# A change to a kernel

A Trainium2 kernel in raw Bass. Each change is traced through the code before it is run; then its result is given, and at the end why.

## The inputs

From the reference program:

~~~python
kernel_name = 'mk_flamingo_gated_d4_seqx_r8_9209a3'
~~~

The reference program's inputs, by name, type and shape:

~~~text
x: float32 [32, 128, 128]
ctx_768: float32 [32, 128, 96]
mask_BxS2_bk0: bool [32, 128]
g_xattn: float32 [4]
g_ffn: float32 [4]
L0_xattn_Wv: float32 [64, 128]
L0_xattn_bv: float32 [64]
L0_xattn_Wt: float32 [64, 96]
L0_xattn_bt: float32 [64]
L0_ffn_phi: float32 [128, 64, 32]
L0_ffn_W: float32 [64, 128, 128]
L0_ffn_b: float32 [64, 128]
L1_xattn_Wq: float32 [128, 128]
L1_xattn_bq: float32 [128]
L1_xattn_Wk: float32 [96, 128]
L1_xattn_bk: float32 [128]
L1_xattn_Wv: float32 [96, 128]
L1_xattn_bv: float32 [128]
L1_xattn_W1: float32 [128, 256]
L1_xattn_b1: float32 [256]
L1_xattn_W2: float32 [256, 128]
L1_xattn_b2: float32 [128]
L1_ffn_classifier_weight: float32 [40, 128]
L1_ffn_e_score_correction_bias: float32 [40]
L1_ffn_gate_up_proj: float32 [40, 128, 128]
L1_ffn_down_proj: float32 [32, 128, 64]
L2_xattn_ln_x_g: float32 [96]
L2_xattn_ln_x_b: float32 [96]
L2_xattn_ln_l_g: float32 [128]
L2_xattn_ln_l_b: float32 [128]
L2_xattn_qn_g: float32 [64]
L2_xattn_kn_g: float32 [64]
L2_xattn_Wq: float32 [128, 128]
L2_xattn_Wkv: float32 [256, 96]
L2_xattn_Wlkv: float32 [256, 128]
L2_xattn_Wo: float32 [128, 128]
L2_xattn_bo: float32 [128]
L2_ffn_gate_w: float32 [8, 128]
L2_ffn_w1: float32 [8, 128, 128]
L2_ffn_b1: float32 [8, 128]
L2_ffn_w2: float32 [8, 128, 128]
L2_ffn_b2: float32 [8, 128]
L3_xattn_w_q: float32 [128, 1024]
L3_xattn_w_kv: float32 [96, 2048]
L3_xattn_w_out: float32 [1024, 128]
L3_xattn_b_out: float32 [128]
L3_ffn_w_router: float32 [128]
L3_ffn_w_block: float32 [128, 128]
~~~

## The kernel

This version passes the check below. Parts that the changes do not touch are left out, as marked.

~~~python
from contextlib import ExitStack
import numpy as np
import concourse.bass as bass
from concourse import mybir
F32 = mybir.dt.float32
ALU = mybir.AluOpType
ACT = mybir.ActivationFunctionType
AX = mybir.AxisListType
B, S, D, C = 32, 128, 128, 96
G = 4
GROUPS = B // G
PAIRS = GROUPS // 2
N = G * S
# ... lines 14 to 20 left out
        self.X = self.sbuf("x_resident", [S, B, D])
        self.ident = self.sbuf("ident", [128, 128])
        self.ones = self.sbuf("ones", [128, 128])
# ... lines 24 to 40 left out
    def sem(self, ctx, name):
        handle = self.nc.alloc_semaphore(name)
        self.layer_semaphores.append(handle)
        return handle
# ... lines 45 to 57 left out
    def turn(i, first=False, last=False):
        body(place(i, 0), None if first else place(i - 1, 1), place(i, 1), None if last else place(i + 1, 0))
        body(place(i, 1), place(i, 0), None if last else place(i + 1, 0), None if last else place(i + 1, 1))
    turn(0, first=True)
# ... lines 62 to 67 left out
class Norm:
    def __init__(self, core, ctx, layer, bank, width=D, slots=2, source=None):
        self.core, self.nc, self.bank, self.width = core, core.nc, bank, width
# ... lines 71 to 78 left out
        sem = lambda name: core.sem(ctx, f"{layer}_{name}")
# ... lines 80 to 92 left out
    def gpsimd_rstd(self, pool, i, s, it):
        core = self.core
        pool.wait_ge(self.mv_done, it + 1)
        self.nc.gpsimd.tensor_tensor(self.veps[:, s, :], self.mv[:, s, :, 1], core.eps[:, 0:G],
                                     ALU.add).then_inc(self.veps_done, 1)
# ... lines 98 to 120 left out
class Bias:
    def __init__(self, core, ctx, layer, row, gate):
        self.core, self.nc, self.row, self.gate = core, core.nc, row, gate
# ... lines 124 to 130 left out
    def gpsimd_add(self, pool, at, normalised):
# ... lines 132 to 134 left out
        self.nc.gpsimd.tensor_tensor(x, x, self.gated[:, :].unsqueeze(1).to_broadcast([S, G, D]),
                                     ALU.add).then_inc(self.added, 1)
# ... lines 137 to 145 left out
def setup(core, x, gates):
    nc, X = core.nc, core.X
    with ExitStack() as ctx:
        raw = core.sbuf("raw_gates", [128, 8], ctx=ctx)
        landed, made = core.sem(ctx, "inputs_landed"), core.sem(ctx, "constants_made")
        with nc.Block() as block:
            @block.sync
            def _(sp):
                sp.dma_start(raw[:, :], gates).then_inc(landed, 16)
                x_rows, first = x.rearrange("b s d -> s b d"), 2 * G
                sp.dma_start(X[:, 0:first, :], x_rows[:, 0:first, :]).then_inc(core.x_landed[0], 16)
                sp.dma_start(X[:, first:, :], x_rows[:, first:, :]).then_inc(core.x_landed[1], 16)
# ... lines 158 to 170 left out
def layer0_cosine(core, ctxT, wvT, bv, wtT, bt, ahead):
    nc, H, EPS = core.nc, 64, 1e-8
    with ExitStack() as ctx:
        sb = lambda name, shape: core.sbuf("c0_" + name, shape, ctx=ctx)
        sem = lambda name: core.sem(ctx, "c0_" + name)
        bank = [core.psum(ctx, f"c0_bank{k}", [128, 512]) for k in range(8)]
# ... lines 177 to 190 left out
        with nc.Block() as block:
# ... lines 192 to 207 left out
            def _(dve):
# ... lines 209 to 212 left out
                def group(at, before, after, after2):
# ... lines 214 to 233 left out
                    nc.vector.scalar_tensor_tensor(
                        out=x, in0=cosine[:, s, :].rearrange("p (j d) -> p j d", j=G), scalar=core.gates[:, 0:1],
                        in1=x, op0=ALU.mult, op1=ALU.add).then_inc(updated, 1)
# ... lines 237 to 291 left out
def layer2_attention(core, ctxT, wq, bq, wk, bk, wv, bv_rows, w1, b1, w2, b2_row, head_mask, ahead):
    nc, HEADS, DH, FF = core.nc, 16, 8, 2 * D
    QUADS, SUB = 4, 4
    STEP = 40
    with ExitStack() as ctx:
        sb = lambda name, shape: core.sbuf("a1_" + name, shape, ctx=ctx)
        sem = lambda name: core.sem(ctx, "a1_" + name)
        score_bank = core.psum(ctx, "a1_score_bank", [128, 2048])
# ... lines 300 to 309 left out
        qT, kT = sb("qT", [D, 2, N]), sb("kT", [D, 2, N])
        km = sb("k_masked", [D, 2, SUB, G, S])
        v, ones = sb("v_spread", [S, 2, G, HEADS, STEP]), sb("ones_spread", [S, SUB, STEP])
        negmax = sb("negmax", [S, 2, HEADS])
# ... lines 314 to 319 left out
        k_ready, q_ready, v_ready, masked = sem("k_ready"), sem("q_ready"), sem("v_ready"), sem("k_masked")
        scored, maxed, shifts, exps = sem("scored"), sem("maxed"), sem("shifts"), sem("exps")
        flips, copies, weighed, keeps = sem("flips"), sem("copies"), sem("weighed"), sem("outputs_kept")
# ... lines 323 to 331 left out
        with nc.Block() as block:
# ... lines 333 to 344 left out
            def _(pool):
                pool.sem_inc(normalised, 2)
                nc.gpsimd.memset(ones[:, :, :], 0.0).then_inc(spread, 1)
# ... lines 348 to 350 left out
                nc.gpsimd.memset(ones[:, :, 0:DH], 1.0).then_inc(spread, 1)
                pool.wait_ge(weights, LOADED)
                def mask_keys(at):
                    i, s, it = at
                    settled(pool, k_ready, it + 1, passed)
                    for k in range(SUB):
                        nc.gpsimd.tensor_scalar(km[:, s, k, :, :], kT[:, s, :].rearrange("p (b n) -> p b n", b=G),
                                                mask[:, k:k + 1], None, ALU.mult).then_inc(masked, 1)
# ... lines 359 to 377 left out
            def _(dve):
# ... lines 379 to 385 left out
                def bias_values(at, ps):
                    i, s, it = at
                    dve.wait_ge(v_projected, it + 1)
                    nc.vector.tensor_tensor(
                        v[:, s, :, :, 0:DH], ps[:, :].rearrange("p (b h e) -> p b h e", b=G, h=HEADS),
                        bv_s[:, :].rearrange("p (h e) -> p h e", h=HEADS).unsqueeze(1).to_broadcast([S, G, HEADS, DH]),
                        ALU.add).then_inc(v_ready, 1)
                def shift(at, b):
                    n, u = at[2] * G + b, b % 2
                    dve.wait_ge(scored, n + 1)
                    for h in range(2):
                        nc.vector.tensor_reduce(negmax[:, u, 8 * h:8 * h + 8], half_scores(h), AX.X, ALU.max,
                                                negate=True).then_inc(maxed, 1)
                    dve.wait_ge(flips, n * QUADS + QUADS)
                    for h in range(2):
                        dve.wait_ge(maxed, n * 2 + h + 1)
                        nc.vector.tensor_tensor(probs[:, u, 8 * h:8 * h + 8], half_scores(h),
                                                negmax[:, u, 8 * h:8 * h + 8].unsqueeze(2).to_broadcast([S, 8, S]),
                                                ALU.add).then_inc(shifts, 1)
# ... lines 405 to 407 left out
                def update(at):
# ... lines 409 to 412 left out
                    nc.vector.scalar_tensor_tensor(
                        out=x, in0=work_bank[:, :].rearrange("p (j d) -> p j d", j=G), scalar=core.gates[:, 1:2],
                        in1=x, op0=ALU.mult, op1=ALU.add).then_inc(updated, 1)
                for k in range(SUB):
                    dve.wait_ge(k_ready, 1)
                    nc.vector.tensor_scalar(km[:, 0, k, :, :], kT[:, 0, :].rearrange("p (b n) -> p b n", b=G),
                                            mask[:, k:k + 1], None, ALU.mult).then_inc(masked, 1)
# ... lines 420 to 441 left out
            def _(act):
# ... lines 443 to 445 left out
                def bias_keys(at, ps):
                    act.wait_ge(k_projected, at[2] + 1)
                    nc.scalar.activation(kT[:, at[1], :], ps[:, :], ACT.Identity, bias=bk_s[:, 0:1]).then_inc(k_ready, 1)
                def bias_queries(at, ps):
                    act.wait_ge(q_projected, at[2] + 1)
                    nc.scalar.activation(qT[:, at[1], :], ps[:, :], ACT.Identity, bias=bq_s[:, 0:1]).then_inc(q_ready, 1)
                def exponentiate(at, b):
                    for h in range(2):
                        act.wait_ge(shifts, (at[2] * G + b) * 2 + h + 3)
                        e = probs[:, b % 2, 8 * h:8 * h + 8]
                        nc.scalar.activation(e, e, ACT.Exp, scale=DH ** -0.5).then_inc(exps, 1)
                def copy_turned(at, b, q):
                    n = at[2] * G + b
                    act.wait_ge(weighed, n + 1)
                    act.wait_ge(flips, n * QUADS + q + 1 + 2 * QUADS)
# ... lines 461 to 507 left out
            def _(pe):
                pe.sem_inc(flips, 2 * QUADS)
# ... lines 510 to 524 left out
                def scores(at, b):
                    i, s, it = at
                    if b == 0:
                        pe.wait_ge(q_ready, it + 1)
                        pe.wait_ge(masked, it * SUB + SUB)
# ... lines 530 to 534 left out
                    last.then_inc(scored, 1)
                def turn(at, b, q):
                    n = at[2] * G + b
                    pe.wait_ge(copies, n * QUADS + q + 1)
                    pe.wait_ge(exps, n * 2 + q // 2 + 1)
# ... lines 540 to 542 left out
                    last.then_inc(flips, 1)
                def weigh(at, b):
# ... lines 545 to 552 left out
                    for part in range(2):
                        for k in range(SUB):
                            for r in range(QUADS):
                                first = SUB * STEP * r + 32 * k
# ... lines 557 to 626 left out
def layer6_attention(core, ctxT, held):
    nc, HEADS, DH = core.nc, 16, 64
    TILES = HEADS * DH // 128
    PROJECTIONS = 3 * TILES
    with ExitStack() as ctx:
        sb = lambda name, shape: core.sbuf("a3_" + name, shape, ctx=ctx)
        sem = lambda name: core.sem(ctx, "a3_" + name)
        score_bank = core.psum(ctx, "a3_score_bank", [128, 1024])
# ... lines 635 to 642 left out
        qT, kT = sb("qT", [128, 2, TILES, N]), sb("kT", [128, 2, TILES, N])
        v = sb("v", [S, 2, G, HEADS * DH])
        negmax, sums, rsums = sb("negmax", [S, 2, 8]), sb("sums", [S, 2, 8]), sb("rsums", [S, 2, 8])
# ... lines 646 to 651 left out
        scored, maxed, shifts, exps = sem("scored"), sem("maxed"), sem("shifts"), sem("exps")
        summed, inverted, normalised = sem("summed"), sem("inverted"), sem("normalised")
        flips, copies, weighed, oT_ready = sem("flips"), sem("copies"), sem("weighed"), sem("oT_ready")
# ... lines 655 to 658 left out
        def projection_out(s, n):
            if n < 2 * TILES:
                return (qT, kT)[n % 2][:, s, n // 2, :]
# ... lines 662 to 665 left out
        with nc.Block() as block:
# ... lines 667 to 679 left out
            def _(pool):
# ... lines 681 to 683 left out
                def normalise(at, p):
                    n, u = at[2] * PAIRED + p, p % 2
                    pool.wait_ge(inverted, n + 1)
                    nc.gpsimd.tensor_tensor(probs[:, u], probs[:, u],
                                            rsums[:, u, :].unsqueeze(2).to_broadcast([S, 8, S]),
# ... lines 689 to 703 left out
            def _(dve):
# ... lines 705 to 713 left out
                def shift(at, p):
                    n, u = at[2] * PAIRED + p, p % 2
                    scores = score_bank[:, :].rearrange("p (h k) -> p h k", h=8)
                    dve.wait_ge(scored, n + 1)
                    nc.vector.tensor_reduce(negmax[:, u, :], scores, AX.X, ALU.max, negate=True).then_inc(maxed, 1)
                    dve.wait_ge(flips, n + 1)
                    dve.wait_ge(maxed, n + 1)
                    nc.vector.tensor_tensor(probs[:, u], scores, negmax[:, u, :].unsqueeze(2).to_broadcast([S, 8, S]),
                                            ALU.add).then_inc(shifts, 1)
                def total(at, p):
                    n, u = at[2] * PAIRED + p, p % 2
                    dve.wait_ge(exps, n + 1)
                    nc.vector.tensor_reduce(sums[:, u, :], probs[:, u], AX.X, ALU.add).then_inc(summed, 1)
# ... lines 727 to 729 left out
                def update(at, b):
# ... lines 731 to 734 left out
                    nc.vector.scalar_tensor_tensor(out=x, in0=mix_bank[:, 0:D], scalar=core.gates[:, 3:4],
                                                   in1=x, op0=ALU.mult, op1=ALU.add).then_inc(updated, 1)
                for n in range(1, PROJECTIONS, 2):
                    empty_start(n)
                shift(FIRST, 0)
                shift(FIRST, 1)
                total(FIRST, 0)
                shift(FIRST, 2)
                total(FIRST, 1)
                def group(at, before, after, after2):
                    for p in range(PAIRED):
# ... lines 746 to 749 left out
                        if pair:
                            shift(*pair)
# ... lines 752 to 762 left out
            def _(act):
# ... lines 764 to 774 left out
                def exponentiate(at, p):
                    n, u = at[2] * PAIRED + p, p % 2
                    act.wait_ge(shifts, n + 2)
                    nc.scalar.activation(probs[:, u], probs[:, u], ACT.Exp, scale=DH ** -0.5).then_inc(exps, 1)
                def copy_turned(at, p):
                    n, u = at[2] * PAIRED + p, p % 2
                    act.wait_ge(weighed, n + 1)
                    act.wait_ge(flips, n + 3)
# ... lines 783 to 815 left out
            def _(pe):
                pe.sem_inc(flips, 2)
# ... lines 818 to 835 left out
                def scores(at, p):
# ... lines 837 to 839 left out
                    for k in range(4):
                        for r in range(2):
                            rows, tokens = slice(64 * r, 64 * r + 64), slice(b * S, (b + 1) * S)
                            last = nc.tensor.matmul(score_bank[:, (4 * r + k) * S:(4 * r + k + 1) * S],
                                                    qT[rows, s, 4 * j + k, tokens], kT[rows, s, 4 * j + k, tokens],
                                                    start=True, stop=True)
                    last.then_inc(scored, 1)
                def turn(at, p):
# ... lines 848 to 852 left out
                    last.then_inc(flips, 1)
                def weigh(at, p):
# ... lines 855 to 858 left out
                    for k in range(4):
                        for r in range(2):
                            h = 8 * j + 2 * k + r
                            last = nc.tensor.matmul(out_bank[64 * r:64 * r + 64, k * S:(k + 1) * S],
                                                    v[:, s, b, h * DH:(h + 1) * DH], turned[:, u, 4 * r + k, :],
# ... lines 864 to 918 left out
def layer7_selected_gelu(core, w_router, w_block, out):
    nc, SELECTED = core.nc, S * 3 // 4
    ROUNDS = SELECTED // 8
    with ExitStack() as ctx:
        sb = lambda name, shape: core.sbuf("f3_" + name, shape, ctx=ctx)
        sem = lambda name: core.sem(ctx, "f3_" + name)
        bank = [core.psum(ctx, f"f3_bank{k}", [128, 512]) for k in range(8)]
# ... lines 926 to 932 left out
        weights, scored, score_kept, gelu_done, diff_done, updated = (
            sem(n) for n in ("weights", "scored", "score_kept", "gelu_done", "diff_done", "updated"))
# ... lines 935 to 938 left out
        with nc.Block() as block:
            @block.sync
            def _(sp):
                load(sp, weights, [(wr[:, :], w_router), (wb[:, :], w_block)])
                for g in range(GROUPS):
                    sp.wait_ge(finished, g + 1)
                    sp.dma_start(out_groups[:, g], core.X[:, g * G:g * G + G, :]).then_inc(stored, 16)
                sp.wait_ge(stored, 16 * GROUPS)
            @block.gpsimd
            def _(pool):
# ... lines 949 to 951 left out
                def group(at, before, after, after2):
# ... lines 953 to 957 left out
                    nc.gpsimd.tensor_tensor(x, x, gn[:, s], ALU.add).then_inc(updated, 1)
# ... lines 959 to 963 left out
            def _(dve):
                norm.vector(dve, 0, 0, 0)
                norm.vector(dve, 0, 1, 1)
                def group(at, before, after, after2):
# ... lines 968 to 970 left out
                    dve.wait_ge(scored, it + 1)
# ... lines 972 to 994 left out
                for b in range(B):
                    last = nc.vector.scalar_tensor_tensor(out=core.X[:, b, :], in0=diff[:, b, :], scalar=pick[:, b:b + 1],
                                                          in1=core.X[:, b, :], op0=ALU.mult, op1=ALU.add)
# ... lines 998 to 1000 left out
            def _(act):
                norm.scalar_copy(act, 0, 0, 0)
                norm.scalar_copy(act, 0, 1, 1)
                def group(at, before, after, after2):
# ... lines 1005 to 1008 left out
                    act.wait_ge(scored, it + 1)
# ... lines 1010 to 1015 left out
            def _(pe):
# ... lines 1017 to 1020 left out
                def group(at, before, after, after2):
# ... lines 1022 to 1028 left out
                    last.then_inc(scored, 1)
# ... lines 1030 to 1037 left out
def layer5_experts(core, gate_wT, w1T, b1, w2T, b2, ahead):
# ... lines 1039 to 1041 left out
    with ExitStack() as ctx:
        sb = lambda name, shape: core.sbuf("f2_" + name, shape, ctx=ctx)
        sem = lambda name: core.sem(ctx, "f2_" + name)
        bank = [core.psum(ctx, f"f2_bank{k}", [128, 512]) for k in range(8)]
# ... lines 1046 to 1052 left out
        negmax, shifted, exps, sums, rsums = (sb("negmax", [S, B]), sb("shifted", [S, B, E]), sb("exps", [S, B, E]),
# ... lines 1054 to 1060 left out
        weights, scored, kept, all_turned = sem("weights"), sem("scored"), sem("logits_kept"), sem("xT_kept")
# ... lines 1062 to 1067 left out
        with nc.Block() as block:
# ... lines 1069 to 1078 left out
            def _(act):
# ... lines 1080 to 1089 left out
                nc.scalar.activation(exps[:, :, :], shifted[:, :, :], ACT.Exp).then_inc(exp_done, 1)
# ... lines 1091 to 1094 left out
            def _(dve):
                norm.vector(dve, 0, 0, 0)
                norm.vector(dve, 0, 1, 1)
                def group(at, before, after, after2):
# ... lines 1099 to 1101 left out
                    dve.wait_ge(scored, it + 1)
# ... lines 1103 to 1106 left out
                wide = lambda a: a.unsqueeze(2).to_broadcast([S, B, E])
                dve.wait_ge(kept, GROUPS)
                nc.vector.tensor_reduce(negmax[:, :], logits[:, :, :], AX.X, ALU.max, negate=True).then_inc(chain, 1)
                dve.wait_ge(chain, 1)
                nc.vector.tensor_tensor(shifted[:, :, :], logits[:, :, :], wide(negmax[:, :]), ALU.add).then_inc(ready, 1)
                nc.vector.memset(cand[:, :, :], BIG).then_inc(chain, 1)
                dve.wait_ge(exp_done, 1)
                nc.vector.tensor_reduce(sums[:, :], exps[:, :, :], AX.X, ALU.add).then_inc(chain, 1)
# ... lines 1115 to 1117 left out
                nc.vector.tensor_tensor(cand[:, :, PAD:], exps[:, :, :], wide(rsums[:, :]), ALU.mult).then_inc(chain, 1)
# ... lines 1119 to 1127 left out
                nc.vector.tensor_reduce(counts[:, :], chosen[:, :, :].rearrange("p b e -> p e b"), AX.X,
                                        ALU.add).then_inc(counts_in, 1)
# ... lines 1130 to 1133 left out
                nc.vector.tensor_tensor(wk[:, :, :], w[:, :, :], keep[:, :].unsqueeze(1).to_broadcast([S, B, E]),
# ... lines 1135 to 1137 left out
                for g in range(GROUPS):
                    x = core.X[:, g * G:(g + 1) * G, :]
                    dve.wait_ge(biased, g + 1)
                    nc.vector.tensor_tensor(x, bank[4 + g % 2][:, :].rearrange("p (j d) -> p j d", j=G), x,
                                            ALU.add).then_inc(bias_added, 1)
            @block.tensor
            def _(pe):
# ... lines 1145 to 1148 left out
                def group(at, before, after, after2):
# ... lines 1150 to 1154 left out
                    last.then_inc(scored, 1)
# ... lines 1156 to 1162 left out
                nc.tensor.matmul(bank[6][:, 0:E], core.ones[:, :], counts[:, :], start=True, stop=True)\
# ... lines 1164 to 1184 left out
        with nc.Block() as block:
# ... lines 1186 to 1217 left out
            def _(dve):
                dve.sem_inc(added, 2)
                def group(i, s, it, nxt):
                    x = core.X_groups[:, i, s]
                    for e in range(E):
# ... lines 1223 to 1225 left out
                        for j in range(G):
                            last = nc.vector.scalar_tensor_tensor(
                                out=x[:, j, :], in0=bank[2 + e % 2][:, j * S:(j + 1) * S],
                                scalar=wg_v[:, i, s, j, e:e + 1], in1=x[:, j, :], op0=ALU.mult, op1=ALU.add)
                        last.then_inc(added, 1)
                turns(dve, group)
def layer3_experts(core, held, ahead):
    nc, ER, EZ, TOP, I, SCALE = core.nc, 32, 8, 6, 64, 2.5
    E, PAD = ER + EZ, 8 - TOP
# ... lines 1235 to 1238 left out
    with ExitStack() as ctx:
        sb = lambda name, shape: core.sbuf("f1_" + name, shape, ctx=ctx)
        sem = lambda name: core.sem(ctx, "f1_" + name)
# ... lines 1242 to 1248 left out
        negmax, shifted, exps = sb("negmax", [S, G]), sb("shifted", [S, G, E]), sb("exps", [S, G, E])
# ... lines 1250 to 1263 left out
        with nc.Block() as block:
            @block.sync
            def _(sp):
                sp.sem_inc(weighted, 2)
                load_ahead(sp, ahead)
                def spread_routing(i, s, it, first):
# ... lines 1270 to 1272 left out
                    for q in range(QUADS):
                        if not first:
                            sp.wait_ge(weighted, (it - 1) * STEPS + (q + 1) * PER + 2)
                        rows = spread_rows[s, 2 * PER * q:2 * PER * (q + 1), :].rearrange("(p e) n -> e p n", e=2)
                        for e in range(2):
                            sp.dma_start(w_spread[e * I:(e + 1) * I, q], rows[e].unsqueeze(0).to_broadcast([I, PER, N]))\
# ... lines 1279 to 1297 left out
            def _(dve):
# ... lines 1299 to 1303 left out
                wide = lambda a: a.unsqueeze(2).to_broadcast([S, G, E])
                def route(s, it):
# ... lines 1306 to 1308 left out
                    nc.vector.tensor_reduce(negmax[:, :], logits, AX.X, ALU.max, negate=True).then_inc(chain, 1)
                    dve.wait_ge(chain, step(1))
                    nc.vector.tensor_tensor(shifted[:, :, :], logits, wide(negmax[:, :]), ALU.add).then_inc(shift_done, 1)
                    dve.wait_ge(exp_done, it + 1)
                    nc.vector.tensor_reduce(sums[:, :], exps[:, :, :], AX.X, ALU.add).then_inc(chain, 1)
# ... lines 1314 to 1316 left out
                    nc.vector.tensor_tensor(probs[:, :, :], exps[:, :, :], wide(rsums[:, :]), ALU.mult).then_inc(chain, 1)
                    dve.wait_ge(chain, step(4))
                    nc.vector.tensor_tensor(cand[:, :, PAD:], probs[:, :, :],
                                            bias[:, :].unsqueeze(1).to_broadcast([S, G, E]), ALU.add).then_inc(chain, 1)
# ... lines 1321 to 1332 left out
                    nc.vector.tensor_reduce(wz[:, s, :], w[:, s, :, ER:], AX.X, ALU.add).then_inc(routed, 1)
                norm.vector(dve, 0, 0, 0)
                route(0, 0)
                def group(i, s, it, nxt):
# ... lines 1337 to 1351 left out
                    for j in range(G):
                        last = nc.vector.scalar_tensor_tensor(out=x[:, j, :], in0=norm.xn[:, s, j, :],
                                                              scalar=wz[:, s, j:j + 1], in1=x[:, j, :],
                                                              op0=ALU.mult, op1=ALU.add)
# ... lines 1356 to 1358 left out
                    nc.vector.tensor_tensor(x, acc[s][:, :].rearrange("p (j d) -> p j d", j=G), x, ALU.add)\
# ... lines 1360 to 1362 left out
            def _(act):
                def exp_of(it):
                    act.wait_ge(shift_done, it + 1)
                    nc.scalar.activation(exps[:, :, :], shifted[:, :, :], ACT.Exp).then_inc(exp_done, 1)
# ... lines 1367 to 1428 left out
def layer4_perceiver(core, ctx_nat, lnx_g, lnx_b, lnl_g, lnl_b, q_gamma, k_gamma, held):
    nc, H, DH = core.nc, 2, 64
# ... lines 1431 to 1434 left out
    with ExitStack() as ctx:
        sb = lambda name, shape, dt=F32: core.sbuf("a2_" + name, shape, dt, ctx=ctx)
        sem = lambda name: core.sem(ctx, "a2_" + name)
        score_bank, project_bank = core.psum(ctx, "a2_score_bank", [128, 2048]), core.psum(ctx, "a2_project_bank", [128, 1024])
# ... lines 1439 to 1445 left out
        neg = sb("neg", [S, B, 2, S])
# ... lines 1447 to 1449 left out
        sq, ss, ms, rn = sb("sq", [S, 3 * G * D]), sb("ss", [S, 6 * G]), sb("ms", [S, 6 * G]), sb("rn", [S, 2, 6 * G])
        qT, kT = sb("qT", [D, 2, G, S]), sb("kT", [D, 2, G, 2, S])
        sc, negmax, shift = sb("scores", [S, 2, H, G, 2 * S]), sb("negmax", [S, H, G]), sb("shift", [S, 2, G, H])
        totals, rsum = sb("prob_sums", [S, 2, G, H]), sb("rsum", [S, G, H])
        pT = sb("probsT", [S, G, 4, S])
        o, oT = sb("o", [S, G, D]), sb("oT", [D, N])
        weights, ctx_landed = sem("weights"), [sem("ctx_landed0"), sem("ctx_landed1")]
        neg_done, gain_done = sem("neg_done"), sem("gain_done")
        projected, kept, squares, sums_done, ms_done = (
# ... lines 1459 to 1466 stand in the diff
        nat_groups = ctx_nat.rearrange("(i s j) t c -> t i s j c", s=2, j=G)
# ... lines 1468 to 1473 stand in the diff
        LOADED = 16 * len(loads)
        uses = [(what, t + ahead) for t in SLOTS for what, ahead in (("q", 1), ("c", 3), ("l", 3), ("k_lat", 1), ("k_ctx", 1))
                if there(t + ahead)]
        use = {name: n for n, name in enumerate(uses)}
        with nc.Block() as block:
            @block.sync
            def _(sp):
# ... lines 1481 to 1486 left out
            def _(pool):
                nc.gpsimd.memset(neg[:, :, LAT, :], 0.0).then_inc(neg_done, 1)
                bias.gpsimd_start(pool)
                for t in SLOTS:
                    j = t + 1
                    if there(j):
                        pool.wait_ge(ms_done, j + 1)
                        if j >= 2:
                            pool.wait_ge(shift_ready, j - 1)
                        nc.gpsimd.tensor_tensor(rn[:, j % 2, 2 * G:], ms[:, 2 * G:], core.minus_half[:, 0:4 * G],
                                                ALU.pow).then_inc(k_roots, 1)
                        nc.gpsimd.tensor_tensor(rn[:, j % 2, 0:2 * G], ms[:, 0:2 * G], core.minus_half[:, 0:2 * G],
# ... lines 1499 to 1508 left out
            def _(dve):
                def latent_statistics(j):
# ... lines 1511 to 1513 left out
                    nc.vector.tensor_scalar(n_l.veps[:, s, :], n_l.mv[:, s, :, 1], 1.0 + LN_EPS, LN_EPS * LN_EPS,
                                            ALU.mult, ALU.add).then_inc(n_l.veps_done, 1)
# ... lines 1516 to 1519 left out
                def mean_squares(j):
                    dve.wait_ge(squares, 2 * j + 2)
                    nc.vector.tensor_reduce(ss[:, :], sq[:, :].rearrange("p (n e) -> p n e", e=DH), AX.X, ALU.add)\
# ... lines 1523 to 1526 left out
                    nc.vector.tensor_scalar(ms[:, :], ss[:, :], 1.0 / DH, QK_TINY, ALU.mult, ALU.max).then_inc(ms_done, 1)
                def scale_keys(j):
                    s = j % 2
                    dve.wait_ge(k_roots, j + 1)
                    if j >= 2:
                        dve.wait_ge(work_turned, use["k_ctx", j - 2] + 1)
                    nc.vector.tensor_tensor(
                        kn[:, s].rearrange("p b c (h e) -> p (b c) h e", h=H),
# ... lines 1535 to 1558 stand in the diff
                    nc.vector.reciprocal(rsum[:, :, :], totals[:, j % 2]).then_inc(sums_inverted, 1)
                def normalise_outputs(j):
                    dve.wait_ge(weighed, j + 1)
                    dve.wait_ge(sums_inverted, j + 1)
                    nc.vector.tensor_tensor(o[:, :, :].rearrange("p b (h e) -> p (b h) e", h=H),
                                            out_bank[:, :].rearrange("p (n e) -> p n e", e=DH),
                                            rsum[:, :, :].rearrange("p b h -> p (b h)").unsqueeze(2)
                                            .to_broadcast([S, G * H, DH]), ALU.mult).then_inc(normalised, 1)
                def update(j):
# ... lines 1568 to 1571 left out
                    nc.vector.scalar_tensor_tensor(
                        out=x, in0=out_bank[:, :].rearrange("p (j d) -> p j d", j=G), scalar=core.gates[:, 2:3],
                        in1=x, op0=ALU.mult, op1=ALU.add).then_inc(updated, 1)
                for t in SLOTS:
                    if t == -3:
                        dve.wait_ge(held.landed, held.all)
                        dve.wait_ge(weights, LOADED)
                        nc.vector.tensor_scalar(q_gain[:, :], vecs[:, 4:5], DH ** -0.5, None, ALU.mult).then_inc(gain_done, 1)
                        bias.vector_start()
                    if t == -1:
                        nc.vector.tensor_scalar(neg[:, :, CTX, :], mask_u8[:, :, :], 1.0, MASKED, ALU.subtract, ALU.mult)\
                            .then_inc(neg_done, 1)
                    if there(t - 1):
                        invert_sums(t - 1)
                    if there(t + 1):
                        mean_squares(t + 1)
                    if there(t + 3):
                        n_l.vector_normalise(dve, *at(t + 3))
                        n_c.vector_normalise(dve, *at(t + 3))
                    if there(t + 4):
                        latent_statistics(t + 4)
# ... lines 1593 to 1601 stand in the diff
                        context_statistics(t + 4)
                    if there(t - 1):
                        update(t - 1)
            @block.scalar
            def _(act):
                act.wait_ge(weights, LOADED)
                act.wait_ge(gain_done, 1)
                def copy_turned_probs(j, b):
                    act.wait_ge(flips, G * j + b + 1)
                    if j and b == 0:
                        act.wait_ge(weighed, j)
                    nc.scalar.activation(pT[:, b].rearrange("p a k -> p (a k)"), score_bank[:, 512 * b:512 * b + 512],
# ... lines 1614 to 1628 left out
                def empty_work(what, j, out, **args):
                    n = use[what, j]
                    act.wait_ge(work_turned, n + 1)
                    ps = work_bank[0:C, :] if what == "c" else work_bank[:, :]
                    if what in ("q", "k_lat", "k_ctx"):
                        ps = ps.rearrange("p (b k) -> p b k", b=G)
                    nc.scalar.activation(out, ps, ACT.Identity if "bias" in args else ACT.Copy, **args).then_inc(work_emptied, 1)
# ... lines 1636 to 1644 stand in the diff
                for t in SLOTS:
                    if there(t - 1):
                        copy_turned_probs(t - 1, 0)
                        copy_turned_probs(t - 1, 1)
                    if there(t + 1):
                        empty_work("q", t + 1, qT[:, (t + 1) % 2], scale=q_gain[:, 0:1])
                    if there(t - 1):
# ... lines 1652 to 1663 left out
                    if there(t + 1):
                        empty_work("k_lat", t + 1, kT[:, (t + 1) % 2, :, LAT, :], scale=vecs[:, 5:6])
# ... lines 1666 to 1670 left out
                    if there(t + 1):
                        empty_work("k_ctx", t + 1, kT[:, (t + 1) % 2, :, CTX, :], scale=vecs[:, 5:6])
# ... lines 1673 to 1677 left out
            def _(pe):
                pe.wait_ge(held.landed, held.all)
                def turn(what, j, ready, value, tile_of, width=D):
                    n = use[what, j]
                    pe.wait_ge(ready, value)
                    if n:
                        pe.wait_ge(work_emptied, n)
                    for b in range(G):
                        last = nc.tensor.transpose(work_bank[0:width, b * S:(b + 1) * S], tile_of(b), core.ident[:, :])
                    last.then_inc(work_turned, 1)
                def turn_probs(j):
                    for b in range(G):
                        pe.wait_ge(exps, G * j + b + 1)
                        for k in range(4):
                            last = nc.tensor.transpose(score_bank[:, 512 * b + k * S:512 * b + (k + 1) * S],
                                                       sc[:, j % 2, k // 2, b, (k % 2) * S:(k % 2) * S + S], core.ident[:, :])
                        last.then_inc(flips, 1)
                def project(j, b):
                    bs = slice(b * S, (b + 1) * S)
                    if b == 0:
                        pe.wait_ge(work_emptied, use["l", j] + 1)
                    if j or b:
                        pe.wait_ge(kept, G * j + b)
                    nc.tensor.matmul(both[:, LAT, 0:3 * D], lT[:, j % 2, bs], wl[:, :], start=True, stop=True)
                    nc.tensor.matmul(both[:, CTX, D:3 * D], cT[:, j % 2, bs], wc[:, :], start=True, stop=True)\
                        .then_inc(projected, 1)
# ... lines 1704 to 1718 stand in the diff
                    if j and b == 0:
                        pe.wait_ge(updated, j)
                    for h in range(H):
                        for c in range(2):
                            last = nc.tensor.matmul(out_bank[:, (b * H + h) * DH:(b * H + h + 1) * DH], pT[:, b, 2 * h + c, :],
                                                    kv[:, j % 4, b, c, 1, h * DH:(h + 1) * DH], start=c == 0, stop=c == 1)
                    if b == G - 1:
                        last.then_inc(weighed, 1)
                for t in SLOTS:
# ... lines 1728 to 1760 left out
                    if there(t - 1):
                        pe.wait_ge(oT_ready, t)
                        for b in range(G):
                            bs = slice(b * S, (b + 1) * S)
                            last = nc.tensor.matmul(out_bank[:, bs], oT[:, bs], wo[:, :], start=True, stop=True)
                        last.then_inc(mixed, 1)
def layer1_soft_moe(core, held, w, bias):
# ... lines 1768 to 1778 left out
    with ExitStack() as ctx:
        sb = lambda name, shape: core.sbuf("f0_" + name, shape, ctx=ctx)
        sem = lambda name: core.sem(ctx, "f0_" + name)
        bank = lambda name: core.psum(ctx, f"f0_{name}_bank", [128, 512])
# ... lines 1783 to 1802 left out
        logits, flips, dispatched, expanded, returned = (
            sem(n) for n in ("logits", "flips", "dispatched", "expanded", "returned"))
        raws, exps, backs, slots_kept, backT_kept, factors = (
            sem(n) for n in ("raws", "exps", "backs", "slots_kept", "combineT_kept", "factors"))
# ... lines 1807 to 1814 left out
        group = lambda g: slice(g * G, g * G + G)
        wide = lambda a: a.unsqueeze(1).to_broadcast([S, G, CH])
# ... lines 1817 to 1835 left out
        with nc.Block() as block:
# ... lines 1837 to 1845 left out
            def _(pool):
                for g in range(GROUPS):
                    pool.wait_ge(mv_done, g + 1)
                    nc.gpsimd.tensor_tensor(veps[:, group(g)], mv[:, group(g), 1], core.eps[:, group(g)],
                                            ALU.add).then_inc(veps_done, 1)
# ... lines 1851 to 1856 left out
                def step(due, chunk_due, t, i):
# ... lines 1858 to 1864 left out
                    if at and at[2]:
                        n, c, g, m = at
                        pool.wait_ge(exps, n + 1)
# ... lines 1868 to 1871 left out
                        nc.gpsimd.tensor_tensor(slot_sum[:, :, :], slot_sum[:, :, :] if g > 1 else raw[:, (m - 1) % RING],
                                                raw[:, m % RING], ALU.add).then_inc(pair_sums, 1)
                    at = due(RESCALE)
                    if at:
# ... lines 1876 to 1879 left out
                        nc.gpsimd.tensor_tensor(acc[:, group(g), :], acc[:, group(g), :],
                                                factor[:, m // GROUPS % 3, group(g)].unsqueeze(2).to_broadcast([S, G, D]),
# ... lines 1882 to 1884 left out
            def _(dve):
                nc.vector.memset(neg_row[:, 2, :], BIG).then_inc(rows_new, 1)
                for g in range(GROUPS + 2):
                    if g < GROUPS:
                        for b in range(g * G, g * G + G):
                            last = nc.vector.bn_stats(stats[:, b, :], core.X[:, b, :])
# ... lines 1891 to 1896 left out
                    if g >= 2:
                        dve.wait_ge(rstd_done, g - 1)
                        for b in range((g - 2) * G, (g - 1) * G):
                            nc.vector.tensor_scalar(xn[:, b, :], core.X[:, b, :], mv[:, b, 0:1], rstd[:, b:b + 1],
                                                    ALU.subtract, ALU.mult).then_inc(xn_done, 1)
                def new_maxima(c, m):
                    k = m // GROUPS % 3
                    dve.wait_ge(slot_seen, c * (GROUPS - 1) + GROUPS - 1)
                    nc.vector.tensor_reduce(neg_slot[:, k, :], slot_max[:, :, :].rearrange("p b n -> p n b"), AX.X, ALU.max,
# ... lines 1906 to 1915 left out
                def new_sums(c, m):
                    k = m // GROUPS % 3
                    dve.wait_ge(pair_sums, c * (GROUPS - 1) + GROUPS - 1)
                    nc.vector.tensor_reduce(sums[:, :], slot_sum[:, :, :].rearrange("p b n -> p n b"), AX.X, ALU.add)\
# ... lines 1920 to 1930 left out
                    nc.vector.tensor_tensor(row_sum[:, :], row_sum[:, :], row_part[:, k, :], ALU.add).then_inc(rows_added, 1)
# ... lines 1932 to 1937 left out
                def add(n, c, g, m):
                    dve.wait_ge(rescaled, n + 1)
                    dve.wait_ge(returned, n + 1)
                    nc.vector.tensor_tensor(acc[:, group(g), :], give_banks[m % 2][:, :].rearrange("p (b d) -> p b d", b=G),
                                            acc[:, group(g), :], ALU.add).then_inc(added, 1)
                def finish(g):
                    dve.wait_ge(row_g_done, 1)
                    dve.wait_ge(added, UNITS - GROUPS + g + 1)
                    for b in range(g * G, g * G + G):
                        nc.vector.scalar_tensor_tensor(out=core.X[:, b, :], in0=acc[:, b, :], scalar=row_g[:, b:b + 1],
                                                       in1=core.X[:, b, :], op0=ALU.mult, op1=ALU.add)
                def keep_experts(n, c, g, m):
# ... lines 1950 to 1952 left out
                    nc.vector.tensor_tensor(y[:, m % KEPT], expert_banks[m % 2][:, :].rearrange("p (b d) -> p b d", b=G),
                                            wide(bias_s[:, m // GROUPS % 3, :]), ALU.add).then_inc(y_done, 1)
                def step(due, chunk_due, t, i):
# ... lines 1956 to 1962 left out
                    if at:
# ... lines 1964 to 1967 left out
                        nc.vector.tensor_tensor(e, e, wide(neg_slot[:, m // GROUPS % 3, :]), ALU.add).then_inc(shifts, 1)
# ... lines 1969 to 1988 left out
                    if given:
                        add(*given)
                    if at:
                        n, c, g, m = at
                        nc.vector.tensor_reduce(row_parts[:, group(g)], raw[:, m % RING], AX.X, ALU.max,
# ... lines 1994 to 2002 left out
            def _(act):
# ... lines 2004 to 2007 left out
                def step(due, chunk_due, t, i):
                    at = due(KEEP_TURNED)
                    if at:
                        n, c, g, m = at
                        act.wait_ge(flips, n + 1)
# ... lines 2013 to 2033 left out
                    if at:
# ... lines 2035 to 2038 left out
                        if m >= BACKS:
                            act.wait_ge(flips, n - BACKS + 1)
                        for j in range(G):
                            b = g * G + j
                            last = nc.scalar.activation(back[:, m % BACKS, j, :], raw[:, m % RING, j, :], ACT.Exp,
# ... lines 2044 to 2046 left out
                    if at:
                        n, c, g, m = at
                        act.wait_ge(shifts, n + 1)
                        nc.scalar.activation(raw[:, m % RING], raw[:, m % RING], ACT.Exp).then_inc(exps, 1)
                    ended = chunk_due(FACTOR)
                    if ended:
                        c, m = ended
                        act.wait_ge(diffs, c + 1)
                        nc.scalar.activation(factor[:, m // GROUPS % 3, :], factor[:, m // GROUPS % 3, :],
                                             ACT.Exp).then_inc(factors, 1)
                steps(act, step)
            @block.tensor
            def _(pe):
# ... lines 2060 to 2068 left out
                def expand(n, g, m, round_of_ring):
# ... lines 2070 to 2075 left out
                    for j in range(G):
                        for e in range(EC):
                            rows = slice(e * SLOTS, (e + 1) * SLOTS)
# ... lines 2079 to 2081 left out
                def step(due, chunk_due, t, i):
# ... lines 2083 to 2110 left out
                    if at:
# ... lines 2112 to 2118 left out
                        last.then_inc(flips, 1)
# ... lines 2120 to 2171 left out
        core = Core(nc, ctx)
# ... lines 2173 to 2215 left out
~~~

## The check

Each version is built for the chip and then run in the instruction-level simulator with its race detector on. The run must end, and the outputs must be finite and agree with the reference within bounds. A version can fail by a data race, a semaphore race, a deadlock, NaN or inf, wrong values, a read of memory that it has not written, or a refusal by the build. The simulator fills memory that was never written with NaN and refuses most reads of bytes that still belong to an earlier tile.

## Change 1, to the kernel above

~~~diff
--- before.py
+++ after.py
@@ -1459,8 +1459,8 @@
             sem(n) for n in ("projected", "kept", "squares", "squares_summed", "ms_done"))
         k_roots, q_roots, kn_done = sem("k_roots"), sem("q_roots"), sem("kn_done")
         work_turned, work_emptied = sem("work_turned"), sem("work_emptied")
-        scored, masked, maxed, shift_ready, exps = (
-            sem(n) for n in ("scored", "masked", "maxed", "shift_ready", "exps"))
+        scored, maxed, shift_ready, exps = (
+            sem(n) for n in ("scored", "maxed", "shift_ready", "exps"))
         flips, pT_done, weighed, sums_inverted, normalised = (
             sem(n) for n in ("flips", "pT_done", "weighed", "sums_inverted", "normalised"))
         o_turned, oT_ready, mixed, updated = (sem(n) for n in ("o_turned", "oT_ready", "mixed", "updated"))
@@ -1468,6 +1468,7 @@
         at = lambda j: (j // 2, j % 2, j)
         there = lambda j: 0 <= j < GROUPS
         score_half = lambda p: score_bank[:, 1024 * p:1024 * p + 1024].rearrange("p (h n) -> p h n", h=H)
+        score_at = lambda b, h: 512 * (2 * (b // 2) + h) + 256 * (b % 2)
         both = project_bank[:, :].rearrange("p (c n) -> p c n", c=2)
         loads = [(vecs[0:C, 0:1], lnx_g), (vecs[0:C, 1:2], lnx_b),
                  (vecs[:, 2:3], lnl_g), (vecs[:, 3:4], lnl_b), (vecs[:, 4:5], q_gamma), (vecs[:, 5:6], k_gamma)]
@@ -1535,24 +1536,16 @@
                         kv[:, j % 4, :, :, 0, :].rearrange("p b c (h e) -> p (b c) h e", h=H),
                         rn[:, s, 2 * G:].rearrange("p (n h) -> p n h", h=H).unsqueeze(3).to_broadcast([S, 2 * G, H, DH]),
                         ALU.mult).then_inc(kn_done, 1)
-                def mask_scores(j):
-                    s = j % 2
+                def find_maxima(j):
                     for p in range(2):
                         dve.wait_ge(scored, 2 * j + p + 1)
-                        if j >= 2 and p == 0:
-                            dve.wait_ge(flips, 4 * (j - 1))
-                        nc.vector.tensor_tensor(
-                            sc[:, s, :, 2 * p:2 * p + 2, :].rearrange("p h b k -> p h (b k)"), score_half(p),
-                            neg[:, 4 * j + 2 * p:4 * j + 2 * p + 2].rearrange("p b c k -> p (b c k)").unsqueeze(1)
-                            .to_broadcast([S, H, 2 * 2 * S]), ALU.add).then_inc(masked, 1)
-                    for p in range(2):
-                        dve.wait_ge(masked, 2 * j + p + 1)
-                        nc.vector.tensor_reduce(negmax[:, :, 2 * p:2 * p + 2], sc[:, s, :, 2 * p:2 * p + 2, :], AX.X, ALU.max,
+                        nc.vector.tensor_reduce(negmax[:, :, 2 * p:2 * p + 2],
+                                                score_half(p).rearrange("p h (b k) -> p h b k", b=2), AX.X, ALU.max,
                                                 negate=True).then_inc(maxed, 1)
                     dve.wait_ge(maxed, 2 * j + 2)
                     dve.wait_ge(q_roots, j + 1)
-                    nc.vector.tensor_tensor(shift[:, s], negmax[:, :, :].rearrange("p h b -> p b h"),
-                                            rn[:, s, 0:2 * G].rearrange("p (b h) -> p b h", h=H),
+                    nc.vector.tensor_tensor(shift[:, j % 2], negmax[:, :, :].rearrange("p h b -> p b h"),
+                                            rn[:, j % 2, 0:2 * G].rearrange("p (b h) -> p b h", h=H),
                                             ALU.mult).then_inc(shift_ready, 1)
                 def invert_sums(j):
                     dve.wait_ge(exps, G * j + G)
@@ -1593,9 +1586,7 @@
                     if there(t + 1):
                         scale_keys(t + 1)
                     if there(t):
-                        if t == 0:
-                            dve.wait_ge(neg_done, 2)
-                        mask_scores(t)
+                        find_maxima(t)
                     if there(t - 1):
                         normalise_outputs(t - 1)
                     if there(t + 4):
@@ -1636,9 +1627,12 @@
                 def exponentiate(j):
                     s = j % 2
                     act.wait_ge(shift_ready, j + 1)
+                    if j >= 1:
+                        act.wait_ge(flips, G * j)
                     for b in range(G):
                         for h in range(H):
-                            last = nc.scalar.activation(sc[:, s, h, b, :], sc[:, s, h, b, :], ACT.Exp,
+                            first = score_at(b, h)
+                            last = nc.scalar.activation(sc[:, s, h, b, :], score_bank[:, first:first + 2 * S], ACT.Exp,
                                                         bias=shift[:, s, b, h:h + 1], scale=rn[:, s, b * H + h:b * H + h + 1],
                                                         accum_out=totals[:, s, b, h:h + 1])
                         last.then_inc(exps, 1)
@@ -1704,15 +1698,23 @@
                 def scores(j):
                     s = j % 2
                     pe.wait_ge(work_emptied, use["k_ctx", j] + 1)
+                    if j == 0:
+                        pe.wait_ge(neg_done, 2)
                     if j:
                         pe.wait_ge(pT_done, G * j)
                     for p in range(2):
                         for b in (2 * p, 2 * p + 1):
                             for h in range(H):
                                 r = slice(DH * h, DH * h + DH)
-                                first = 512 * (2 * p + h) + 256 * (b % 2)
-                                last = nc.tensor.matmul(score_bank[:, first:first + 256], qT[r, s, b, :],
-                                                        kT[r, s, b].rearrange("p c k -> p (c k)"), start=True, stop=True)
+                                first = score_at(b, h)
+                                nc.tensor.matmul(score_bank[:, first:first + 256], qT[r, s, b, :],
+                                                 kT[r, s, b].rearrange("p c k -> p (c k)"), start=b % 2 == 0, stop=False)
+                        for b in (2 * p, 2 * p + 1):
+                            for h in range(H):
+                                first, row = score_at(b, h), slice(DH * h, DH * h + 1)
+                                last = nc.tensor.matmul(score_bank[:, first:first + 256], core.ones[row, :],
+                                                        neg[row, 4 * j + b].rearrange("p c k -> p (c k)"), start=False,
+                                                        stop=b % 2 == 1)
                         last.then_inc(scored, 1)
                 def weigh(j, b):
                     pe.wait_ge(pT_done, G * j + b + 1)
~~~

### Trace

1. The hunks in the diff's order.
   - Semaphore `masked` leaves layer4's names.
   - `score_at(b, h)` gives a column in `score_bank` ([128, 2048] fp32, four banks).
   - DVE: `mask_scores` becomes `find_maxima`. The add into `sc` goes, and the maximum is read from PSUM through `score_half(p)`. The waits on `masked` and `flips` go.
   - DVE loop: the wait `neg_done, 2` goes.
   - ACT `exponentiate`: a wait `flips >= G*j` is added, the input is now `score_bank`, and the output is `sc`.
   - PE `scores`: a wait `neg_done, 2` at j == 0, new start/stop flags, and mask matmuls from `core.ones` and `neg`.

2. Columns of `score_at`. (0,0) gives 0, (1,0) gives 256, (0,1) gives 512, (1,1) gives 768, (2,0) gives 1024, (3,0) gives 1280, (2,1) gives 1536, (3,1) gives 1792. The old `first` was 512*(2p+h)+256*(b%2), which is the same value. Each bank holds one (p,h) and two values of b. `score_half(p)` is p, h, n=512, and splitting n into (b k) with b=2 gives k=256. `negmax[:, :, 2p:2p+2]` is [S, H, 2], so the shapes agree.

3. Do the accumulation flags survive two groups in one bank? For p=0 the order is b0h0 (start, bank 0), b0h1 (start, bank 1), b1h0 (no start, bank 0, columns 256-511), b1h1 (no start, bank 1). The start clears the whole bank's bits on all quadrants, since the output has 128 partitions. Columns 256-511 then have clear bits, so b1h0 overwrites. The mask matmuls have start=False and add where the bits are set. The PSUM page of the Trainium skill gives this idiom: `first_mm` only on the first matmul in the bank, the groups on disjoint columns. Here that holds. TensorE writes land in issue order, so no later start intervenes in the bank. The stop flag does nothing on the chip; b0's groups end with stop=False and b1's with stop=True. DVE reads after `scored`, and the skill says that hardware allows a synchronised read of a partial sum. Numerically this closes.

4. What does the mask matmul compute? lhsT is `core.ones[row, :]`, one partition at 0 or 64 and 128 columns; rhs is one partition of `neg`, 256 columns. The output [128, 256] equals neg[row, b, k] broadcast to every query. Before, neg[partition s, ...] was added per query partition. Is `neg` the same on all partitions? It is written from `mask_u8[:, :, :]` into [S, B, CTX, S], while `LAT` is zero. The load of `mask_u8` is left out. A key mask shared by queries would be broadcast over partitions; a mask that varied by query would make the change wrong. The shape `[S, B, S]` with a key axis fits either. The name `mask_u8` beside a context of 128 tokens does not decide it. The deciding line is left out. The two row choices, 0 and 64, taken by head, presuppose rows that agree.

5. Operand rules: K=1 at start partition 0 or 64 on both operands, so the row tile matches. `core.ones` is [128,128]; its dtype default is F32 as for `neg`. Both are in SBUF. `kT[r,...]` and `qT[r,...]` already use r at 0 and 64. Row slice 0:1 has M=128 columns and N=256, at most a bank.

6. Different row tiles into one bank: head 0 uses rows 0-63 and head 1 rows 64-127. Head 0 writes banks 0 and 2, head 1 banks 1 and 3. `score_at` separates the banks by h, and the mask row follows the same h, so each bank meets one row group. K=1 at partition 0 uses a 32-row tile within head 0's 64-row half, while the score matmuls use the 64-row tile. Can two tiles of one bank run at once? Score b1h0 (rows 0-63) and mask b0h0 (row 0) share row group 0, so they do not occupy different row tiles side by side. Between them stands b1h1 and the next mask is in another bank. This closes.

7. Who writes `neg` before PE reads it? Pool's memset of `LAT` increments `neg_done`, and DVE's tensor_scalar at t == -1 increments it again. The PE wait for 2 precedes the first scores at j=0. Both increments are needed for 2, so either order is sound. DVE at t=-1 issues this write before its work at t=0 and does not depend on scores(0), which comes in slot 0 or thereabouts; no cycle. Is the PE reading `neg` at later j? It was written once for all B. `core.ones` was made in setup, whose Block ended earlier.

8. Removed waits on DVE. `flips, 4*(j-1)` guarded `sc[:, s]` against the transposes of j-2. ACT now writes `sc`, and waits `flips >= 4*j`, covering turn_probs of j-1 and earlier, stronger than j-2. That protects `sc[:, s]`.

9. Does that wait deadlock? flips reaches 4j after turn_probs(j-1), whose transposes write `score_bank` itself, at 512*b. So scores(j) must come after turn_probs(j-1) and its copies: `pe.wait_ge(pT_done, G*j)`. Hence at exponentiate(j), `shift_ready` j+1 implies scored(j), hence pT_done 4j, hence flips 4j. The new wait is always already satisfied, so no cycle arises from it.

10. The other direction: who may overwrite `score_bank` while ACT reads it? turn_probs(j) writes bank b after `exps >= G*j+b+1`. With b=0, bank 0 holds scores of (0,h0) and (1,h0). exps for b=0 fires after exponentials of b=0, h=0 and 1 only. Exponentials of (1,0), columns 256-511 of bank 0, have not yet been read. PE transposes for b=0 write columns 0..511, k*S for k=0..3. That overwrites columns 256-511 while ACT reads (1,0) next. Does another wait intervene? `turn_probs` shows its full body: `pe.wait_ge(exps, G * j + b + 1)` and then the transposes. For j=0, exps=1 releases the PE.

11. Trace: ACT does (b0,h0) from 0-255, (b0,h1) from 512-767, increments exps to 1, then (b1,h0) from 256-511. PE with exps >= 1 transposes into 0-511. For b=1, exps 2, it writes 512-1023, whose readers (0,1) and (1,1) are done. For b=2, exps 3, it writes 1024-1535, while (3,0) at 1280 is read next. So b=0 and b=2 race. Before, ACT read `sc` in SBUF and DVE finished with `score_bank` before exponentials, so it was safe.

12. Could the slot order on PE hide it? Lines 1728 to 1760 are left out; some might wait for exps of all four elsewhere. ACT `copy_turned_probs(t - 1, ...)` runs in the next slot, after exponentiate(t-1) on the in-order ACT queue, but that orders copies, not PE. PE's turn_probs(t-1) in slot t might be preceded by other work waiting on ACT that follows exponentiate(t-1), such as `empty_work`. `empty_work("q", t+1)` comes after the first two copies in slot t. In the printed lines no wait by PE requires exps G*j+2 before the b=0 transposes.

13. Weighing. Flags, bank layout, `neg` and deadlock close, subject to the unseen mask load. The gap in step 10 stands: same PSUM bank and columns, PE write against ACT read, unordered by printed lines. The forecast is a data race, with wrong values behind it if the mask varies by query.

Verdict before the run: it fails with a data race (chance of passing: 13 in 100).

### Result

The version failed with a data race.

~~~text
PsumBankConflict: PSUM bank conflict (core 0): PE WRITE(a2_score_bank) and the earlier Activation READ(a2_score_bank) both use PSUM bank 0, partitions 0-31, and nothing orders them: the earlier instruction is Activation instruction #1566 and engine PE is only synchronized with Activation instructions through #1565.
Prior Instruction I-12631 : ACT Activation out=[dt.float32@a2_scores_set+256:[[4096, 128], [1, 256]], dt.float32@a2_prob_sums_set+2:[[16, 128], [1, 1]]] in=[dt.float32@a2_score_bank_set+256:[[2048, 128], [1, 256]], dt.float32@a2_shift_set+2:[[16, 128], [1, 1]], dt.float32@a2_rn_set+2:[[48, 128], [1, 1]], 0] func=ActivationFunctionType.Exp 
Current Instruction I-13073 :  PE Matmult wait:S[a2_exps]>=1 out=[dt.float32@a2_score_bank_set:[[2048, 128], [1, 128]]] in=[dt.float32@ident_set:[[128, 128], [1, 128]], dt.float32@a2_scores_set:[[4096, 128], [1, 128]]] start_tensor_calc=True stop_tensor_calc=True is_transpose=True tile_size=(128, 128) tile_position=(0, 0) 
~~~

## Trying a fix

Step 10 found this fault. The current instruction is PE's transpose released by `a2_exps` >= 1; the earlier one is Activation #1566, reading `a2_score_bank` from column 256, while PE is synchronized only through #1565. Each pair of transposes must wait for both exponentials of its pair of banks.

~~~diff
--- before.py
+++ after.py
@@ -1682,5 +1682,5 @@
                 def turn_probs(j):
                     for b in range(G):
-                        pe.wait_ge(exps, G * j + b + 1)
+                        pe.wait_ge(exps, G * j + 2 * (b // 2) + 2)
                         for k in range(4):
                             last = nc.tensor.transpose(score_bank[:, 512 * b + k * S:512 * b + (k + 1) * S],
~~~

The waits become 2, 2, 4, 4 above `G * j`. Banks 0 and 1 are read only for b = 0, 1, banks 2 and 3 only for b = 2, 3, so every reader is finished. `exponentiate` waits for nothing between its activations, so the later counts cannot deadlock. What remains is what the race hid: `neg` may differ between partitions, its load being left out, and the mask sums are first compared now. That keeps some doubt. Chance of passing: 84 in 100.

The patched version passed the check.

The run confirms the new waits for the check's inputs; the patched version was not run on a chip. The patch cures the fault and keeps the whole change. It gives up the overlap of the transposes for b = 0 and 2 with the exponentials of b = 1 and 3; b = 1 and 3 wait as before. The cause's "both exponentials of its pair of banks" is miscounted: two banks have four exponentials, marked by two increments, and its "pair of transposes" is two blocks of four transposes each. No other printed place needs the same mend.

## Why change 1 failed

Two engines' accesses to one PSUM bank and quadrant must be ordered, whichever columns they touch; the rule is from the message and the Trainium skill's PSUM page. Before the change the exponential worked in place on `sc`, and DVE had left `score_bank` before `shift_ready`. That page measures collisions as errors with wrong data, and the transposes can also overwrite unread scores, so a chip would be exposed to harm.

The trace in hindsight. The forecast of a data race was right, and steps 10 and 11 decided it.

Step 4's doubt about `mask_u8` rested on left-out lines; the patched version keeps the mask matmuls and passed, so the doubt causes no failure on the check's inputs. Step 12 rested on left-out PE lines, and the message settles that none orders the pair.

To carry over. When a consumer is moved from an SBUF copy to reading PSUM directly, recheck every wait that lets TensorE write that bank again: the count must cover every earlier read by another engine of that bank in the quadrants written, not only the reads of the block the increment was named for.
